# A change to a kernel

A Trainium2 kernel in Tile for eight cores. Each change is traced through the code before it is run; then its result is given, and at the end why.

## The inputs

From the reference program:

~~~python
kernel_name = 'mk_metaformer_d1_conv_nchw384_r2_755444'
~~~

The reference program's inputs, by name, type and shape, before any split over the cores:

~~~text
x: bfloat16 [16, 192, 32, 32]
L0_conv_weight: bfloat16 [192, 1, 7, 7]
L0_ffn_W1: bfloat16 [768, 192]
L0_ffn_b1: bfloat16 [768]
L0_ffn_W2: bfloat16 [192, 768]
L0_ffn_b2: bfloat16 [192]
~~~

## The kernel

This version passes the check below.

~~~python
import ml_dtypes
import numpy as np
from concourse import mybir, bass
from concourse.expressions import smax, smin
from concourse.libnrt import PhysicalAddress
from concourse.replica_groups import get_dma_mask_from_physical, logical_to_physical_core_id
bf = mybir.dt.bfloat16
f32 = mybir.dt.float32
AF = mybir.ActivationFunctionType
OP = mybir.AluOpType
AX = mybir.AxisListType
G8 = [list(range(8))]
EPS = 1e-5
QB = 128.0
QC = float(np.float32(128.0 - 1e-5))
def input_shard_spec():
    return {}
def _loc(q, node):
    return PhysicalAddress.from_phys(logical_to_physical_core_id(q, node), node_id=node)
def kernel(tc, ins, outs):
    nc = tc.nc
    x, out = ins["x"], outs[0]
    wc, W1, b1, W2, b2 = (ins[k] for k in ("L0_conv_weight", "L0_ffn_W1", "L0_ffn_b1", "L0_ffn_W2", "L0_ffn_b2"))
    h = np.arange(768)
    oh1 = np.zeros((128, 6, 5), np.float32)
    for g in range(5):
        oh1[:, :, g] = (h // 153 == g).astype(np.float32).reshape(6, 128).T
    ohT1 = np.stack([(h // 153 == g).astype(np.float32) for g in range(5)])
    val1 = (h < 765).astype(np.float32).reshape(6, 128).T.copy()
    r2 = np.arange(192)
    oh2 = np.zeros((96, 2, 5), np.float32)
    for g in range(5):
        oh2[:, :, g] = (r2 // 38 == g).astype(np.float32).reshape(2, 96).T
    ohT2 = np.stack([(r2 // 38 == g).astype(np.float32) for g in range(5)])
    val2 = (r2 < 190).astype(np.float32).reshape(2, 96).T.copy()
    ind = np.zeros((112, 14), np.float32)
    for p in range(112):
        ind[p, p % 14] = 1.0
    NB = 128 + 30 + 10 + 14
    pb = np.zeros((128, NB), np.float32)
    pb[:, 0:128] = np.eye(128)
    pb[:, 128:158] = oh1.reshape(128, 30)
    pb[:96, 158:168] = oh2.reshape(96, 10)
    pb[:112, 168:182] = ind
    pk = np.zeros((128, NB + 8), np.float32)
    pk[:, 0:NB] = pb
    pk[:, NB : NB + 6] = val1
    pk[:96, NB + 6 : NB + 8] = val2
    pkT = np.concatenate([ohT1, ohT2], axis=1)
    mk = np.zeros((8, 9), np.float32)
    mk3 = np.zeros((8, 3, 32), np.float32)
    for p in range(8):
        hf = p // 4
        mk[p, 4 * hf : 4 * hf + 4] = 1.0
        mk[p, 8] = 1.0 - hf
        mk3[p, 0, 4 * hf : 4 * hf + 4] = 1.0
        mk3[p, 1, 16:24] = 1.0
        mk3[p, 2, 24:28] = 1.0
    t_pk = nc.inline_tensor(pk, name="tpk")
    t_pkT = nc.inline_tensor(pkT, name="tpkT")
    t_one = nc.inline_tensor(np.ones((14, 3072), ml_dtypes.bfloat16), name="tone")
    t_mk = nc.inline_tensor(mk, name="tmk")
    t_mk3 = nc.inline_tensor(mk3, name="tmk3")
    t_mk2 = nc.inline_tensor(mk3[0, 1:3, 16:32].copy(), name="tmk2")
    wq = nc.dram_tensor("wq_scratch", [192, 27, 8], bf, kind="Internal")
    with (
        tc.sbuf_pool(name="sb", bufs=1) as P1,
        tc.sbuf_pool(name="wk", bufs=2) as P2,
        tc.psum_pool(name="psC", bufs=3) as PC,
        tc.psum_pool(name="psS", bufs=1) as PS,
        tc.psum_pool(name="psM", bufs=4) as PM,
    ):
        def mm():
            return PM.tile([128, 512], f32, name="mm")
        def small():
            return PS.tile([128, 512], f32, name="sm")
        def place(e):
            pid = e.partition_id()
            half = (pid // 4).with_bounds(min_val=0, max_val=1)
            rb = (pid % 4).with_bounds(min_val=0, max_val=3)
            start = smin(smax(8 * rb - 3, 0), 18).with_bounds(min_val=0, max_val=18)
            eoff = (6 + start - 8 * rb).with_bounds(min_val=0, max_val=6)
            return pid, half, start, eoff
        pid_s, half_s, start_s, eoff_s = place(nc.sync)
        pid_g, half_g, start_g, eoff_g = place(nc.gpsimd)
        wt = P1.tile([96, 2, 49], bf, name="wt")
        nc.scalar.dma_start(out=wt[:], in_=wc[:, :, :, :].rearrange("(t p) o i j -> p t (o i j)", t=2))
        pkt = P1.tile([128, NB + 8], f32, name="pkt")
        nc.scalar.dma_start(out=pkt[:], in_=t_pk[:, :])
        nhalf = P1.tile([128, 8], f32, name="nhalf")
        nc.vector.memset(nhalf[:], -0.5)
        dmy = P1.tile([128, 8], f32, name="dmy")
        nc.vector.memset(dmy[:], 1.0)
        nc.scalar.activation(dmy[:], dmy[:], AF.Sqrt)
        base3 = [9 * half_s, 9 * half_s + 3]
        base1 = [2 * half_s + 6, 8 * half_s + 7]
        xr = []
        def load_x(q):
            t = P1.tile([112, 4, 24, 32], bf, name=f"xr{q}")
            xr.append(t)
            for c in range(8):
                for b0, nb, sl in ((base3[q], 3, 0), (base1[q], 1, 3)):
                    src = x[bass.ds(b0, nb), :, bass.ds(start_s, 14), :].rearrange("b (g c) r w -> c r (b g) w", c=8)[c]
                    nc.sync.dma_start(out=t[14 * c : 14 * c + 14, sl : sl + nb].rearrange("p b g w -> p (b g) w"), in_=src)
        load_x(0)
        stg = P1.tile([128, 12288], bf, name="y1")
        w1 = stg[:, 0:1152].rearrange("p (t c) -> p t c", t=6)
        w2 = stg[0:96, 1152:2688].rearrange("p (t c) -> p t c", t=2)
        sg1 = stg[:, 2688:3852].rearrange("p (t c) -> p t c", t=6)
        sg2 = stg[0:96, 3852:5388].rearrange("p (t c) -> p t c", t=2)
        pktT = P1.tile([5, 960], f32, name="pktT")
        xw = [P1.tile([126, 24, 32, 4], bf, name=f"xw{q}") for q in range(2)]
        xh = [P1.tile([126, 24, 38, 4], bf, name=f"xh{q}") for q in range(2)]
        nc.sync.dma_start(out=xw[0][112:126].rearrange("p g w b -> p (g w b)"), in_=t_one[:, :])
        nc.sync.dma_start(out=w1, in_=W1[:, :].rearrange("(t p) c -> p t c", p=128))
        nc.sync.dma_start(out=w2, in_=W2[:, :].rearrange("(t p) c -> p t c", p=96))
        nc.sync.dma_start(out=pktT[:], in_=t_pkT[:, :])
        load_x(1)
        nc.sync.dma_start(out=xw[1][112:126].rearrange("p g w b -> p (g w b)"), in_=t_one[:, :])
        wpad = P1.tile([96, 2, 27, 8], bf, name="wpad")
        nc.vector.memset(wpad[:], 0.0)
        nc.vector.memset(wpad[:, :, 13:14, 7:8], 1.0)
        T = P1.tile([126, 24, 8, 64], bf, name="T")
        nc.gpsimd.memset(xh[0][:, :, 0:3, :], 0.0)
        nc.gpsimd.memset(xh[0][:, :, 35:38, :], 0.0)
        nc.vector.memset(T[0:112, 0:8], 0.0)
        nc.gpsimd.memset(T[0:112, 8:24], 0.0)
        wt4 = wt[:].rearrange("p t (i j) -> p t i j", j=7)
        wa = P1.tile([96, 2, 7, 7], f32, name="wa")
        wb = P1.tile([96, 2, 7, 7], f32, name="wb")
        wc4 = P1.tile([96, 2, 7, 7], f32, name="wc4")
        for i in range(7):
            nc.vector.tensor_tensor(wa[:, :, i, :], wt4[:, :, i, :], wt4[:, :, :, 6 - i], OP.add)
        for i in range(7):
            nc.vector.tensor_copy(wb[:, :, i, :], wa[:, :, :, 6 - i])
        for i in range(7):
            nc.vector.tensor_tensor(wc4[:, :, i, :], wa[:, :, i, :], wb[:, :, :, 6 - i], OP.add)
        nc.vector.tensor_scalar(wpad[:, :, 10:17, 0:7], wc4[:], 0.25, None, OP.mult)
        nc.gpsimd.dma_start(out=wq[:, :, :].rearrange("(t p) e d -> p t (e d)", t=2), in_=wpad[:].rearrange("p t e d -> p t (e d)"))
        s_ = wq[:, bass.ds(eoff_g, 21), :]
        nc.gpsimd.dma_start(out=T[112:126].rearrange("p g c f -> p (g c) f"), in_=bass.AP(tensor=s_.tensor, offset=s_.offset, ap=[[8, 14], [216, 192], [1, 64]]))
        for c in range(8):
            s_ = wq[:, bass.ds(eoff_g, 21), :].rearrange("(g c) e d -> c g (e d)", c=8)[c]
            nc.gpsimd.dma_start(out=T[14 * c : 14 * c + 14, :, c, :], in_=bass.AP(tensor=s_.tensor, offset=s_.offset, ap=[[8, 14], [8 * 216, 24], [1, 64]]))
        nc.gpsimd.memset(xh[1][:, :, 0:3, :], 0.0)
        nc.gpsimd.memset(xh[1][:, :, 35:38, :], 0.0)
        cb = P1.tile([128, NB], bf, name="cb")
        nc.vector.tensor_copy(cb[:], pkt[:, 0:NB])
        idb = cb[:, 0:128]
        idf = pkt[:, 0:128]
        indb = cb[0:112, 168:182]
        ones3 = P1.tile([3, 128], f32, name="ones3")
        nc.vector.memset(ones3[:], 1.0)
        mkt = P1.tile([128, 9], f32, name="mkt")
        mk3t = P1.tile([3, 32], f32, name="mk3t")
        mk2t = P1.tile([2, 16], f32, name="mk2t")
        W1A = P1.tile([96, 768], bf, name="W1A")
        W1B = P1.tile([98, 768], bf, name="W1B")
        W2T = P1.tile([128, 6, 2, 96], bf, name="W2T")
        b2b = P1.tile([96, 2], bf, name="b2b")
        b2c = P1.tile([96, 2], f32, name="b2c")
        with nc.allow_non_contiguous_dma(reason="bias columns"):
            nc.gpsimd.dma_start(out=sg1[:, :, 192:193], in_=b1[:].rearrange("(t p o) -> p t o", p=128, o=1))
            nc.gpsimd.dma_start(out=b2b[:], in_=b2[:].rearrange("(t p) -> p t", p=96))
        nc.gpsimd.dma_start(out=mkt[:], in_=t_mk[bass.ds(pid_g, 1), :].partition_broadcast(128))
        nc.gpsimd.dma_start(out=mk3t[:], in_=t_mk3[bass.ds(pid_g, 1), :, :].rearrange("o p f -> p (o f)"))
        nc.gpsimd.dma_start(out=mk2t[:], in_=t_mk2[:, :])
        xA = P1.tile([96, 8, 256], bf, name="xA")
        xB = P1.tile([98, 8, 256], bf, name="xB")
        NI = [3, 3, 2]
        Gt = [P1.tile([96, 8, 2, n, 256], bf, name=f"G{i}") for i, n in enumerate(NI)]
        NX = [1, 3, 1, 1, 2]
        lg = [P1.tile([n, 1], f32, name=f"lg{k}") for k, n in enumerate(NX)]
        gam = [P1.tile([n, 8], f32, name=f"gam{k}") for k, n in enumerate(NX)]
        with tc.collective(replica_groups=G8, shared_outs=[t[:] for t in gam + Gt], sems=8) as cc, tc.manual_schedule():
            sems = cc.sems
            def send_out(s):
                G = Gt[s]
                src = G[:, 0].rearrange("p h i f -> p (h i f)")
                for arm in tc.SwitchCoreId([mybir.EngineType.Pool], n=128):
                    rank = arm.logical % 8
                    base = arm.logical - rank
                    tgt = _loc(base, arm.node_id_4)
                    if rank != 0:
                        mask = get_dma_mask_from_physical(arm.pa.phys, tgt.phys)
                        dst = G[:, rank].rearrange("p h i f -> p (h i f)")
                        cc.remote_dma(dst, src, remote_sem=sems[5 + s], pid=tgt.pnc, routing_id=tgt.rid, dma_engine_mask=mask)
                    else:
                        n = 0
                        for r in range(1, 8):
                            sp = _loc(base + r, arm.node_id_4)
                            n += bin(get_dma_mask_from_physical(sp.phys, arm.pa.phys)).count("1")
                        cc.wait_inc(sems[5 + s], n, acquire=[G[:]])
                with tc.If(pid_s == 0):
                    for hf in range(2):
                        if s < 2:
                            b0 = 9 * hf + 3 * s
                            o = out[b0 : b0 + 3]
                        else:
                            o = out[6:8] if hf == 0 else out[8:16:7]
                        for i in range(NI[s]):
                            for hh in range(2):
                                nc.sync.dma_start(out=o[i, 96 * hh : 96 * hh + 96].rearrange("c (b r) w -> c b (r w)", b=4), in_=G[:, 4 * hf : 4 * hf + 4, hh, i, :])
            def exch_send(k, pmx, P):
                n = NX[k]
                tp = small()
                nc.tensor.transpose(tp[0:n, 0:P], pmx, idf[0:P, 0:P])
                nc.vector.tensor_reduce(lg[k][:], tp[0:n, 0:P], AX.X, OP.max)
                return cc.remote_dma_broadcast_einops(gam[k][:], lg[k][:], remote_sem=sems[k], repeat="R p c -> S p (R c)")
            def exch_recv(k, inc, name):
                n = NX[k]
                cc.wait_inc(sems[k], inc, acquire=[gam[k][:]])
                gm = P2.tile([3, 4, 8], f32, name="gm")
                bp = small()
                if n == 1:
                    nc.vector.tensor_tensor(gm[0:1, 0], gam[k][:], mkt[0:1, 0:8], OP.mult)
                    nb, no = 8, 1
                elif n == 3:
                    nc.vector.tensor_tensor(gm[:], gam[k][:].unsqueeze(1).to_broadcast([3, 4, 8]), mk3t[:].rearrange("p (a b) -> p a b", b=8), OP.mult)
                    nb, no = 32, 2
                else:
                    nc.vector.tensor_tensor(gm[0:2, 0:2], gam[k][:].unsqueeze(1).to_broadcast([2, 2, 8]), mk2t[:].rearrange("p (a b) -> p a b", b=8), OP.mult)
                    nb, no = 16, 1
                nc.tensor.matmul(bp[:, 0:nb], lhsT=ones3[0:n, :], rhs=gm[0:n, 0 : nb // 8].rearrange("p a b -> p (a b)"), start=True, stop=True)
                gx = P2.tile([128, 2], f32, name="gx")
                nc.vector.tensor_reduce(gx[:, 0:no], bp[:, 0:nb].rearrange("p (o f) -> p o f", o=no), AX.X, OP.max)
                ga = P2.tile([128, 2], f32, name="ga")
                nc.vector.tensor_scalar(ga[:, 0:no], gx[:, 0:no], EPS, 1.0 / QB, OP.add, OP.mult)
                gb = P2.tile([128, 2], f32, name="gb")
                nc.vector.scalar_tensor_tensor(gb[:, 0:no], gx[:, 0:no], 1.0 / QC, ga[:, 0:no], OP.mult, OP.max)
                sc = P1.tile([128, 2], f32, name="sc" + name)
                nc.vector.reciprocal(sc[:, 0:no], gb[:, 0:no])
                return sc
            fr = {}
            def front_a(q):
                xsq = P1.tile([112, 24, 32, 4], bf, name="xsq")
                nc.scalar.activation(xsq[:].rearrange("p g w b -> p b g w"), xr[q][:], AF.Square)
                xo = xw[q][0:112].rearrange("p g w b -> p b g w")
                nc.vector.tensor_copy(xo[:, :, 0:16], xr[q][:, :, 0:16])
                nc.gpsimd.tensor_copy(xo[:, :, 16:24], xr[q][:, :, 16:24])
                fr[q] = xsq
            def front_b(q):
                xwf = xw[q][:].rearrange("p g w b -> p g (w b)")
                xsf = fr[q][:].rearrange("p g w b -> p g (w b)")
                ps = small()
                for g in range(24):
                    nc.tensor.matmul(ps[:, 0:14], lhsT=xwf[0:112, g, :], rhs=indb, start=(g == 0), stop=(g == 23))
                for g in range(24):
                    nc.tensor.matmul(ps[:, 16:30], lhsT=xsf[:, g, :], rhs=indb, start=(g == 0), stop=(g == 23))
                fr[q] = ps
            def front_c(q):
                ps = fr[q]
                m = P2.tile([128, 14], f32, name="m")
                nc.vector.tensor_scalar(m[:], ps[:, 0:14], 1.0 / 192, None, OP.mult)
                m2 = P2.tile([128, 14], f32, name="m2")
                nc.vector.tensor_tensor(m2[:], m[:], m[:], OP.mult)
                v = P2.tile([128, 14], f32, name="v")
                nc.vector.scalar_tensor_tensor(v[:], ps[:, 16:30], 1.0 / 192, m2[:], OP.mult, OP.subtract)
                v2 = P2.tile([128, 14], f32, name="v2")
                nc.vector.tensor_scalar(v2[:], v[:], 0.0, 1e-6, OP.max, OP.add)
                sd = P2.tile([128, 14], f32, name="sd")
                nc.scalar.activation(sd[:], v2[:], AF.Sqrt)
                r = P2.tile([128, 14], f32, name="r")
                nc.vector.reciprocal(r[:], sd[:])
                rb = P2.tile([128, 126], bf, name="rb")
                nc.vector.tensor_copy(rb[:, 0:112].rearrange("p (a b) -> p a b", b=14), r[:].unsqueeze(1).to_broadcast([128, 8, 14]))
                nc.vector.scalar_tensor_tensor(rb[:, 112:126], m[:], -1.0, r[:], OP.mult, OP.mult)
                fr[q] = rb
            def front_d(q):
                pr = small()
                nc.tensor.matmul(pr[0:126, 0:128], lhsT=fr[q][:], rhs=idb, start=True, stop=True)
                RM = P2.tile([126, 1, 128], bf, name="RM")
                nc.scalar.copy(RM[:, 0], pr[0:126, 0:128])
                xwf = xw[q][:].rearrange("p g w b -> p g (w b)")
                xhf = xh[q][:].rearrange("p g w b -> p g (w b)")
                for h_ in range(2):
                    gs_ = slice(12 * h_, 12 * h_ + 12)
                    nc.vector.tensor_tensor(xhf[:, gs_, 12:140], xwf[:, gs_], RM[:].to_broadcast([126, 12, 128]), OP.mult)
            tt = P1.tile([128, 2, 8, 194], bf, name="tt")
            def conv(q, b):
                xwf = xw[q][:].rearrange("p g w b -> p g (w b)")
                xhf = xh[q][:].rearrange("p g w b -> p g (w b)")
                pc = PC.tile([128, 512], f32, name="pc")
                for g in range(8 * b, 8 * b + 8):
                    o = pc[:, (g % 8) * 64 : (g % 8) * 64 + 64]
                    Tg = T[:, g].rearrange("p c (o d) -> p c o d", d=8)
                    for d in range(8):
                        if d < 7:
                            l, rr = xhf[:, g, 4 * d : 4 * d + 128], Tg[:, :, :, d]
                        else:
                            l, rr = xwf[0:112, g, :], Tg[0:112, :, :, d]
                        nc.tensor.matmul(o, lhsT=l, rhs=rr, start=(d == 0), stop=(d == 7))
                nc.scalar.copy(tt[:, q, :, 64 * b : 64 * b + 64], pc[:].rearrange("p (k r) -> p r k", r=8))
            def ln2_a(q):
                st = P2.tile([128, 8, 6], f32, name="st")
                mv = P2.tile([128, 8, 2], f32, name="mv")
                for rw in range(8):
                    nc.vector.bn_stats(st[:, rw, :], tt[:, q, rw, 0:192])
                for rw in range(8):
                    nc.vector.bn_aggr(mv[:, rw, :], st[:, rw, :])
                ve = P2.tile([128, 8], f32, name="ve")
                nc.vector.tensor_scalar(ve[:], mv[:, :, 1], 1e-5, None, OP.add)
                rs = P2.tile([128, 8], f32, name="rs")
                nc.gpsimd.tensor_tensor(rs[:], ve[:], nhalf[:], OP.pow)
                nc.vector.tensor_scalar(tt[:, q, :, 193], mv[:, :, 0], -1.0, None, OP.mult)
                nc.vector.tensor_tensor(tt[:, q, :, 192], ve[:], rs[:], OP.mult)
                rsb = P2.tile([128, 8], bf, name="rsb")
                nc.vector.tensor_copy(rsb[:], rs[:])
                dg = P2.tile([128, 8, 128], bf, name="dg")
                nc.vector.tensor_tensor(dg[:], idb.unsqueeze(1).to_broadcast([128, 8, 128]), rsb[:].unsqueeze(2).to_broadcast([128, 8, 128]), OP.mult)
                fr[q] = dg
            def ln2_b(q):
                dg = fr[q]
                for rh in range(2):
                    for hh in range(2):
                        P, xo = (96, xA) if hh == 0 else (98, xB)
                        dst = xo[:, 4 * q : 4 * q + 4].rearrange("p b (r w) -> p r b w", r=8)
                        pt = mm()
                        for j in range(4):
                            r_ = 4 * rh + j
                            nc.tensor.matmul(pt[0:P, 128 * j : 128 * j + 128], lhsT=tt[:, q, 7 - r_, 96 * hh : 96 * hh + P], rhs=dg[:, 7 - r_].rearrange("p (w b) -> p b w", b=4), start=True, stop=True)
                        i_ = pt[0:P].rearrange("p (r b w) -> p r b w", r=4, b=4)
                        if hh == 0:
                            nc.scalar.copy(dst[:, 4 * rh : 4 * rh + 4], i_)
                        else:
                            nc.vector.tensor_copy(dst[:, 4 * rh : 4 * rh + 4], i_)
            y1s = []
            mxs = P1.tile([128, 2, 4], f32, name="mxs")
            mxp = P1.tile([128, 2, 2, 4], f32, name="mxp")
            def ffn1(q):
                y1v = y1s[q]
                for bk in range(2):
                    ra = xA[:, 4 * q + 2 * bk : 4 * q + 2 * bk + 2, :].rearrange("p b f -> p (b f)")
                    rb_ = xB[:, 4 * q + 2 * bk : 4 * q + 2 * bk + 2, :].rearrange("p b f -> p (b f)")
                    for t in range(6):
                        py = mm()
                        nc.tensor.matmul(py[:], lhsT=W1A[:, 128 * t : 128 * t + 128], rhs=ra, start=True, stop=False)
                        nc.tensor.matmul(py[:], lhsT=W1B[:, 128 * t : 128 * t + 128], rhs=rb_, start=False, stop=True)
                        nc.scalar.copy(y1v[:, t, 512 * bk : 512 * bk + 512], py[:])
                        if t % 3 == 2:
                            th = t // 3
                            nc.vector.tensor_reduce(mxp[:, q, th, 2 * bk : 2 * bk + 2], y1v[:, 3 * th : 3 * th + 3, 512 * bk : 512 * bk + 512].rearrange("p t (b f) -> p b t f", b=2), AX.XY, OP.max, apply_absolute_value=True)
                nc.vector.tensor_tensor(mxs[:, q], mxp[:, q, 0], mxp[:, q, 1], OP.max)
            SETS = [[(0, 0, 2, 0), (0, 2, 1, 2)], [(1, 0, 2, 0), (1, 2, 1, 2)], [(0, 3, 1, 0), (1, 3, 1, 1)]]
            def ffn2(s, sc):
                G = Gt[s]
                for q, b0, nb, gi in SETS[s]:
                    f0, n = 256 * b0, 256 * nb
                    hv = y1s[q][:, :, f0 : f0 + n]
                    nc.scalar.activation(hv, hv, AF.Gelu, scale=sc)
                    for hh in range(2):
                        p2 = mm()
                        for k in range(6):
                            nc.tensor.matmul(p2[0:96, 0:n], lhsT=W2T[:, k, hh, :], rhs=y1s[q][:, k, f0 : f0 + n], start=(k == 0), stop=(k == 5))
                        nc.scalar.activation(G[:, 0, hh, gi : gi + nb, :], p2[0:96, 0:n].rearrange("p (b f) -> p b f", b=nb), AF.Identity, bias=b2c[:, hh : hh + 1])
                ni = NI[s]
                pmx = P2.tile([128, 3], f32, name="pmx")
                if s < 2:
                    nc.vector.tensor_reduce(pmx[0:96, 0:1], G[:, 0], AX.XYZ, OP.max, apply_absolute_value=True)
                    return exch_send(2 + s, pmx[0:96, 0:1], 96)
                nc.vector.tensor_reduce(pmx[0:96, 0:2], G[:, 0].rearrange("p h i f -> p i h f"), AX.XY, OP.max, apply_absolute_value=True)
                return exch_send(4, pmx[0:96, 0:2], 96)
            idp = idb.rearrange("p (w b) -> p b w", b=4)
            def final(s, sc):
                G = Gt[s]
                for q, b0, nb, gi in SETS[s]:
                    for hh in range(2):
                        tf = mm()
                        tfv = tf[0:96, 0 : 256 * nb].rearrange("p (b r w) -> p r b w", b=nb, r=8)
                        for r_ in range(8):
                            nc.tensor.matmul(tfv[:, r_], lhsT=tt[:, q, 7 - r_, 96 * hh : 96 * hh + 96], rhs=idp[:, b0 : b0 + nb], start=True, stop=True)
                        g_ = G[:, 0, hh, gi : gi + nb, :]
                        nc.vector.scalar_tensor_tensor(g_, g_, sc if q == 0 or s < 2 else sc2z[0:96, 0:1], tf[0:96, 0 : 256 * nb].rearrange("p (b f) -> p b f", b=nb), OP.mult, OP.add)
                send_out(s)
            gs = P1.tile([5, 4], f32, name="gs")
            nm = P1.tile([128, 8], f32, name="nm")
            rsum = P1.tile([128, 6], f32, name="rsum")
            def weights_a():
                pm = small()
                for t in range(6):
                    nc.tensor.matmul(pm[0:5, 0:192], lhsT=cb[:, 128 + 5 * t : 133 + 5 * t], rhs=w1[:, t, :], start=(t == 0), stop=(t == 5))
                nc.vector.tensor_reduce(gs[:, 0:1], pm[0:5, 0:192], AX.X, OP.add)
                pm = small()
                for j in range(4):
                    t, f = j // 2, j % 2
                    nc.tensor.matmul(pm[0:5, 0:384], lhsT=cb[0:96, 158 + 5 * t : 163 + 5 * t], rhs=w2[:, t, 384 * f : 384 * f + 384], start=(j == 0), stop=(j == 3))
                nc.vector.tensor_reduce(gs[:, 1:2], pm[0:5, 0:384], AX.X, OP.add)
                nc.vector.tensor_scalar(gs[:, 2:3], gs[:, 0:1], -1.0 / (153 * 192), None, OP.mult)
                nc.vector.tensor_scalar(gs[:, 3:4], gs[:, 1:2], -1.0 / (38 * 768), None, OP.mult)
            def weights_b():
                pm = small()
                for t in range(6):
                    nc.tensor.matmul(pm[:, t : t + 1], lhsT=pktT[:, 128 * t : 128 * t + 128], rhs=gs[:, 2:3], start=True, stop=True)
                for t in range(2):
                    nc.tensor.matmul(pm[0:96, 6 + t : 7 + t], lhsT=pktT[:, 768 + 96 * t : 864 + 96 * t], rhs=gs[:, 3:4], start=True, stop=True)
                nc.vector.tensor_copy(nm[:, 0:6], pm[:, 0:6])
                nc.vector.tensor_copy(nm[0:96, 6:8], pm[0:96, 6:8])
                nc.vector.tensor_copy(b2c[:], b2b[:])
            def signs1():
                for t in range(6):
                    nc.scalar.activation(sg1[:, t, 0:192], w1[:, t, :], AF.Sign, bias=nm[:, t : t + 1], scale=pkt[:, NB + t : NB + t + 1], accum_out=rsum[:, t : t + 1])
                nc.vector.tensor_copy(sg1[:, :, 193], rsum[:])
            def signs2():
                for t in range(2):
                    nc.scalar.activation(sg2[:, t, :], w2[:, t, :], AF.Sign, bias=nm[0:96, 6 + t : 7 + t], scale=pkt[0:96, NB + 6 + t : NB + 7 + t])
            def w1_t():
                for part in range(2):
                    P, dst = (96, W1A) if part == 0 else (98, W1B)
                    for hf in range(2):
                        pt = mm()
                        for j in range(3):
                            nc.tensor.matmul(pt[0:P, 128 * j : 128 * j + 128], lhsT=sg1[:, 3 * hf + j, 96 * part : 96 * part + P], rhs=idb, start=True, stop=True)
                        nc.vector.tensor_copy(dst[:, 384 * hf : 384 * hf + 384], pt[0:P, 0:384])
            def w2_t():
                for hh in range(2):
                    for hf in range(2):
                        pt = mm()
                        for j in range(3):
                            k = 3 * hf + j
                            nc.tensor.matmul(pt[:, 96 * j : 96 * j + 96], lhsT=sg2[:, hh, 128 * k : 128 * k + 128], rhs=cb[0:96, 0:96], start=True, stop=True)
                        nc.vector.tensor_copy(W2T[:, 3 * hf : 3 * hf + 3, hh, :], pt[:, 0:288].rearrange("p (k f) -> p k f", k=3))
            front_a(0)
            front_b(0)
            front_c(0)
            front_d(0)
            weights_a()
            front_a(1)
            conv(0, 0)
            conv(0, 1)
            front_b(1)
            front_c(1)
            conv(0, 2)
            front_d(1)
            weights_b()
            ln2_a(0)
            signs1()
            signs2()
            conv(1, 0)
            conv(1, 1)
            conv(1, 2)
            w1_t()
            w2_t()
            y1t = P1.tile([128, 12288], bf, name="y1")
            y1s += [y1t[:, 6144 * q : 6144 * q + 6144].rearrange("p (t f) -> p t f", t=6) for q in range(2)]
            ln2_b(0)
            ffn1(0)
            pm0 = P2.tile([128, 3], f32, name="pmx")
            nc.vector.tensor_reduce(pm0[:, 0:1], mxs[:, 0, 0:3], AX.X, OP.max)
            ln2_a(1)
            i0 = exch_send(0, pm0[:, 0:1], 128)
            ln2_b(1)
            ffn1(1)
            pm1 = P2.tile([128, 3], f32, name="pmx")
            nc.vector.tensor_reduce(pm1[:, 0:1], mxs[:, 1, 0:3], AX.X, OP.max)
            nc.vector.tensor_copy(pm1[:, 1:3], mxs[:, :, 3])
            i1 = exch_send(1, pm1[:], 128)
            sA = exch_recv(0, i0, "A")
            j0 = ffn2(0, sA[:, 0:1])
            sB = exch_recv(1, i1, "B")
            j1 = ffn2(1, sB[:, 0:1])
            sC = exch_recv(2, j0, "C")
            final(0, sC[0:96, 0:1])
            j2 = ffn2(2, sB[:, 1:2])
            sD = exch_recv(3, j1, "D")
            final(1, sD[0:96, 0:1])
            sE = exch_recv(4, j2, "E")
            sc2z = P1.tile([128, 1], f32, name="sc2z")
            nc.vector.tensor_tensor(sc2z[:], sE[:, 0:1], mkt[:, 8:9], OP.mult)
            final(2, sE[0:96, 0:1])
~~~

## The check

Each version is built for the chip and then run in the instruction-level simulator with its race detector on. The run must end, and the outputs must be finite and agree with the reference within bounds. A version can fail by a data race, a semaphore race, a deadlock, NaN or inf, wrong values, a read of memory that it has not written, or a refusal by the build. The simulator fills memory that was never written with NaN and refuses most reads of bytes that still belong to an earlier tile. Tile gives a tile its slot at its first write; tiles of one tag take their slots in the order in which the code first writes them, while other ready work may be reordered; a deadlock over slots is found when the kernel is built.

## Change 1, to the kernel above

~~~diff
--- before.py
+++ after.py
@@ -121,10 +121,11 @@
         nc.vector.memset(wpad[:], 0.0)
         nc.vector.memset(wpad[:, :, 13:14, 7:8], 1.0)
         T = P1.tile([126, 24, 8, 64], bf, name="T")
-        nc.gpsimd.memset(xh[0][:, :, 0:3, :], 0.0)
-        nc.gpsimd.memset(xh[0][:, :, 35:38, :], 0.0)
-        nc.vector.memset(T[0:112, 0:8], 0.0)
-        nc.gpsimd.memset(T[0:112, 8:24], 0.0)
+        nc.vector.memset(T[0:112, 0:7], 0.0)
+        nc.gpsimd.memset(T[0:112, 16:24], 0.0)
+        for q in range(2):
+            nc.gpsimd.memset(xh[q][:, :, 0:3, :], 0.0)
+            nc.gpsimd.memset(xh[q][:, :, 35:38, :], 0.0)
         wt4 = wt[:].rearrange("p t (i j) -> p t i j", j=7)
         wa = P1.tile([96, 2, 7, 7], f32, name="wa")
         wb = P1.tile([96, 2, 7, 7], f32, name="wb")
@@ -136,14 +137,14 @@
         for i in range(7):
             nc.vector.tensor_tensor(wc4[:, :, i, :], wa[:, :, i, :], wb[:, :, :, 6 - i], OP.add)
         nc.vector.tensor_scalar(wpad[:, :, 10:17, 0:7], wc4[:], 0.25, None, OP.mult)
-        nc.gpsimd.dma_start(out=wq[:, :, :].rearrange("(t p) e d -> p t (e d)", t=2), in_=wpad[:].rearrange("p t e d -> p t (e d)"))
-        s_ = wq[:, bass.ds(eoff_g, 21), :]
-        nc.gpsimd.dma_start(out=T[112:126].rearrange("p g c f -> p (g c) f"), in_=bass.AP(tensor=s_.tensor, offset=s_.offset, ap=[[8, 14], [216, 192], [1, 64]]))
+        nc.scalar.dma_start(out=wq[:, :, :].rearrange("(t p) e d -> p t (e d)", t=2), in_=wpad[:].rearrange("p t e d -> p t (e d)"))
+        nc.vector.memset(T[0:112, 7:16], 0.0)
+        pid_a, half_a, start_a, eoff_a = place(nc.scalar)
+        s_ = wq[:, bass.ds(eoff_a, 21), :]
+        nc.scalar.dma_start(out=T[112:126].rearrange("p g c f -> p (g c) f"), in_=bass.AP(tensor=s_.tensor, offset=s_.offset, ap=[[8, 14], [216, 192], [1, 64]]))
         for c in range(8):
-            s_ = wq[:, bass.ds(eoff_g, 21), :].rearrange("(g c) e d -> c g (e d)", c=8)[c]
-            nc.gpsimd.dma_start(out=T[14 * c : 14 * c + 14, :, c, :], in_=bass.AP(tensor=s_.tensor, offset=s_.offset, ap=[[8, 14], [8 * 216, 24], [1, 64]]))
-        nc.gpsimd.memset(xh[1][:, :, 0:3, :], 0.0)
-        nc.gpsimd.memset(xh[1][:, :, 35:38, :], 0.0)
+            s_ = wq[:, bass.ds(eoff_a, 21), :].rearrange("(g c) e d -> c g (e d)", c=8)[c]
+            nc.scalar.dma_start(out=T[14 * c : 14 * c + 14, :, c, :], in_=bass.AP(tensor=s_.tensor, offset=s_.offset, ap=[[8, 14], [8 * 216, 24], [1, 64]]))
         cb = P1.tile([128, NB], bf, name="cb")
         nc.vector.tensor_copy(cb[:], pkt[:, 0:NB])
         idb = cb[:, 0:128]
@@ -236,8 +237,7 @@
                 xsq = P1.tile([112, 24, 32, 4], bf, name="xsq")
                 nc.scalar.activation(xsq[:].rearrange("p g w b -> p b g w"), xr[q][:], AF.Square)
                 xo = xw[q][0:112].rearrange("p g w b -> p b g w")
-                nc.vector.tensor_copy(xo[:, :, 0:16], xr[q][:, :, 0:16])
-                nc.gpsimd.tensor_copy(xo[:, :, 16:24], xr[q][:, :, 16:24])
+                nc.vector.tensor_copy(xo, xr[q][:])
                 fr[q] = xsq
             def front_b(q):
                 xwf = xw[q][:].rearrange("p g w b -> p g (w b)")
@@ -342,18 +342,25 @@
                             nc.vector.tensor_reduce(mxp[:, q, th, 2 * bk : 2 * bk + 2], y1v[:, 3 * th : 3 * th + 3, 512 * bk : 512 * bk + 512].rearrange("p t (b f) -> p b t f", b=2), AX.XY, OP.max, apply_absolute_value=True)
                 nc.vector.tensor_tensor(mxs[:, q], mxp[:, q, 0], mxp[:, q, 1], OP.max)
             SETS = [[(0, 0, 2, 0), (0, 2, 1, 2)], [(1, 0, 2, 0), (1, 2, 1, 2)], [(0, 3, 1, 0), (1, 3, 1, 1)]]
-            def ffn2(s, sc):
+            def gelu(s, i, sc):
+                q, b0, nb, gi = SETS[s][i]
+                hv = y1s[q][:, :, 256 * b0 : 256 * (b0 + nb)]
+                nc.scalar.activation(hv, hv, AF.Gelu, scale=sc)
+            def ffn2(s, i):
+                q, b0, nb, gi = SETS[s][i]
+                f0, n = 256 * b0, 256 * nb
+                for hh in range(2):
+                    p2 = mm()
+                    for k in range(6):
+                        nc.tensor.matmul(p2[0:96, 0:n], lhsT=W2T[:, k, hh, :], rhs=y1s[q][:, k, f0 : f0 + n], start=(k == 0), stop=(k == 5))
+                    o = Gt[s][:, 0, hh, gi : gi + nb, :]
+                    p2v = p2[0:96, 0:n].rearrange("p (b f) -> p b f", b=nb)
+                    if hh == 0:
+                        nc.scalar.activation(o, p2v, AF.Identity, bias=b2c[:, hh : hh + 1])
+                    else:
+                        nc.vector.tensor_scalar(o, p2v, b2c[:, hh : hh + 1], None, OP.add)
+            def ymax(s):
                 G = Gt[s]
-                for q, b0, nb, gi in SETS[s]:
-                    f0, n = 256 * b0, 256 * nb
-                    hv = y1s[q][:, :, f0 : f0 + n]
-                    nc.scalar.activation(hv, hv, AF.Gelu, scale=sc)
-                    for hh in range(2):
-                        p2 = mm()
-                        for k in range(6):
-                            nc.tensor.matmul(p2[0:96, 0:n], lhsT=W2T[:, k, hh, :], rhs=y1s[q][:, k, f0 : f0 + n], start=(k == 0), stop=(k == 5))
-                        nc.scalar.activation(G[:, 0, hh, gi : gi + nb, :], p2[0:96, 0:n].rearrange("p (b f) -> p b f", b=nb), AF.Identity, bias=b2c[:, hh : hh + 1])
-                ni = NI[s]
                 pmx = P2.tile([128, 3], f32, name="pmx")
                 if s < 2:
                     nc.vector.tensor_reduce(pmx[0:96, 0:1], G[:, 0], AX.XYZ, OP.max, apply_absolute_value=True)
@@ -421,47 +428,60 @@
                         nc.vector.tensor_copy(W2T[:, 3 * hf : 3 * hf + 3, hh, :], pt[:, 0:288].rearrange("p (k f) -> p k f", k=3))
             front_a(0)
             front_b(0)
+            weights_a()
             front_c(0)
             front_d(0)
-            weights_a()
             front_a(1)
             conv(0, 0)
-            conv(0, 1)
             front_b(1)
             front_c(1)
+            conv(0, 1)
+            front_d(1)
+            nc.scalar.activation(dmy[:], dmy[:], AF.Gelu)
             conv(0, 2)
-            front_d(1)
             weights_b()
             ln2_a(0)
             signs1()
+            conv(1, 0)
             signs2()
-            conv(1, 0)
             conv(1, 1)
             conv(1, 2)
             w1_t()
+            ln2_b(0)
             w2_t()
             y1t = P1.tile([128, 12288], bf, name="y1")
             y1s += [y1t[:, 6144 * q : 6144 * q + 6144].rearrange("p (t f) -> p t f", t=6) for q in range(2)]
-            ln2_b(0)
+            ln2_a(1)
             ffn1(0)
             pm0 = P2.tile([128, 3], f32, name="pmx")
             nc.vector.tensor_reduce(pm0[:, 0:1], mxs[:, 0, 0:3], AX.X, OP.max)
-            ln2_a(1)
+            ln2_b(1)
             i0 = exch_send(0, pm0[:, 0:1], 128)
-            ln2_b(1)
             ffn1(1)
+            sA = exch_recv(0, i0, "A")
             pm1 = P2.tile([128, 3], f32, name="pmx")
             nc.vector.tensor_reduce(pm1[:, 0:1], mxs[:, 1, 0:3], AX.X, OP.max)
             nc.vector.tensor_copy(pm1[:, 1:3], mxs[:, :, 3])
             i1 = exch_send(1, pm1[:], 128)
-            sA = exch_recv(0, i0, "A")
-            j0 = ffn2(0, sA[:, 0:1])
+            gelu(0, 0, sA[:, 0:1])
+            gelu(0, 1, sA[:, 0:1])
+            ffn2(0, 0)
             sB = exch_recv(1, i1, "B")
-            j1 = ffn2(1, sB[:, 0:1])
+            gelu(1, 0, sB[:, 0:1])
+            ffn2(0, 1)
+            j0 = ymax(0)
+            gelu(1, 1, sB[:, 0:1])
+            ffn2(1, 0)
+            gelu(2, 0, sB[:, 1:2])
+            ffn2(1, 1)
             sC = exch_recv(2, j0, "C")
+            j1 = ymax(1)
             final(0, sC[0:96, 0:1])
-            j2 = ffn2(2, sB[:, 1:2])
+            gelu(2, 1, sB[:, 1:2])
+            ffn2(2, 0)
+            ffn2(2, 1)
             sD = exch_recv(3, j1, "D")
+            j2 = ymax(2)
             final(1, sD[0:96, 0:1])
             sE = exch_recv(4, j2, "E")
             sc2z = P1.tile([128, 1], f32, name="sc2z")
~~~

### Trace

1. Hunks in order.
- Memset hunk: zeroing of `T` is split 0:7 and 7:16 on the vector engine and 16:24 on Pool; the `xh[1]` pads move up beside `xh[0]`.
- Weight hunk: the `wq` write and the nine reads into `T` move from the gpsimd queue to the scalar queue, with new names `pid_a` to `eoff_a`.
- `front_a`: one vector copy replaces a vector and a Pool copy into `xw[q]`.
- `ffn2` is split into `gelu`, `ffn2` and `ymax`; the hh=1 evacuation goes to `nc.vector.tensor_scalar`.
- Main sequence: `weights_a()` moves between `front_b(0)` and `front_c(0)`, touching tag `sm` (bufs=1); `front_d(1)`, `ln2_a(1)`, `ln2_b`, `exch_send(0)`, `exch_recv` and the set work are interleaved anew; a dummy Gelu on `dmy` appears. Tags `sm`, `mm`, `pmx`, `dg`, `y1` see new orders.

2. Is all of `T` written? Groups 0..6 by `T[0:112, 0:7]`, 7..15 by `T[0:112, 7:16]`, 16..23 by `T[0:112, 16:24]`: 24 groups. Partitions 112..125 come from the `T[112:126]` DMA. The per-c DMAs write `T[14 * c : 14 * c + 14, :, c, :]` over zeroed bytes, c=0 on rows 0..13, c=4 on 56..69, c=7 on 98..111. All three memsets precede them in the code, so the tracked overlap orders them. The `xh` pads, columns 0:3 and 35:38 for both q, are written once each before `conv`. Covered.

3. Do the moved DMAs keep the order from `wq` write to `wq` read? The Trainium skill's DMA page says two DMAs on one queue are not ordered; the reader must wait for the first one's completion semaphore. The write and reads name the same `wq` handle, and Tile generates the waits from access history; the queue change removes no handle. The scalar engine is an HWDGE issuer, no cast or accumulation occurs (bf to bf), and `eoff_a` comes from `place(nc.scalar)` on that same engine. The largest offset is 6, 6+21=27 rows, within `wq`'s 27. Descriptors: 14 partitions of 192 runs in the whole DMA, far below 65,535 even on one engine. No fault.

4. `front_a`: `xo` is p, b, g, w, shape 112,4,24,32, equal to `xr[q]`. Both are SBUF bf16 and the bytes equal the union of 0:16 and 16:24. Legal.

5. New evacuation: `nc.vector.tensor_scalar(o, p2v, b2c[:, hh : hh + 1], None, OP.add)`. One PSUM tensor input, fp32 [96,1] pointer scalar, SBUF output. `b2c` is written in `weights_b`, before. The value is the same sum as Identity with a bias. Legal.

6. Does each gelu run before its matmul and only once? `gelu(0,0)`, `gelu(0,1)`, `ffn2(0,0)`, `gelu(1,0)`, `ffn2(0,1)`, `ymax(0)`, `gelu(1,1)`, `ffn2(1,0)`, `gelu(2,0)`, `ffn2(1,1)`, later `gelu(2,1)`, `ffn2(2,0)`, `ffn2(2,1)`. All six pairs occur once. `mxs`, the absolute maxima, is complete from `ffn1(0)` and `ffn1(1)` before either in-place gelu range is touched. Column slices differ per set. `ymax(1)` precedes `final(1)`, and `ymax(2)` precedes `final(2)`, which overwrites G. `sc2z` is still assigned before `final(2)`. Values hold.

7. Exchanges: each core sends 0, then receives 0, sends 1, receives 1, sends 2, receives 2, sends 3, and so on; every receive k follows that core's own send k. `final(0)`'s `cc.wait_inc(sems[5 + s], n, ...)` on rank 0 needs peers' `send_out(0)`, which depends only on exchanges 0 to 2, already sent by rank 0. No cross-core cycle. Semaphores are distinct per k.

8. Tag `y1`: `y1t` is first written in `ffn1(0)`; the last readers of `stg` views are `w1_t` and `w2_t`, both earlier in the code. Tag `dg`, bufs=2: the allocations from `ln2_a(0)` and `ln2_a(1)` both fit. `pmx` tiles are each read by the following send. `fr[1]` is replaced by `ln2_a(1)` after `front_d(1)` has used `rb`; `conv(1, 2)` precedes `ln2_a(1)`, so `tt[:, 1]` is filled. Clean.

9. Tag `sm`, pool `psS` with `bufs=1`: one slot. `front_b(0)` does `ps = small()` and writes columns 0:14 and 16:30, then `fr[q] = ps`. Its readers are in `front_c(0)`: `nc.vector.tensor_scalar(m[:], ps[:, 0:14], ...)` and `scalar_tensor_tensor(v[:], ps[:, 16:30], ...)`. Previously `front_c(0)` came directly after. Now `weights_a()` stands between, with `pm = small()` and a first write by matmul `pm[0:5, 0:192]`. Does that write get a slot? The only slot still belongs to `ps`, whose release depends on all its accessors, the two vector reads included.

10. Follow the queues in code order. PE: 48 `front_b(0)` matmuls, then the `weights_a` matmul, held until the vector reads in `front_c(0)` have finished. Vector: first `nc.vector.tensor_reduce(gs[:, 0:1], pm[0:5, 0:192], ...)`, held until the `weights_a` matmul; only behind it the read of `ps` for `m`. The vector engine is strict FIFO by the Trainium skill's tensor engine page. So PE waits for vector and vector waits for PE. The second `pm` in `weights_a` would be blocked behind the first as well.

11. Can reordering break the cycle? If ready work may pass, the `front_c(0)` reads are ready once `ps` is full, could go ahead of the blocked reduce, and would free the slot. The whole sequence sits in `tc.manual_schedule()`, whose name and the hand interleaving here indicate code order being kept. Its implementation is not printed, and the Trainium skill does not say. In every other place the next `small()` follows the previous tile's last reader: `front_b(1)` then `front_c(1)` then `conv(0, 1)` then `front_d(1)`; `tp` and `bp` are read at once. This is the only overlap of two live `sm` tiles in either version, so nothing printed shows such an overlap being resolved.

12. Remaining place: `dmy` Gelu reads the result of its own Sqrt of 1.0, finite, and nothing uses it.

13. Weighing: the data paths, values and exchanges close. The one place left open is two live tiles on a one-slot tag. With code order held, the release of `ps` stands behind an instruction that needs the slot, and the build should report the cycle before simulation. If the schedule may move `front_c(0)`'s reads forward, the version would pass. The forecast is a slot deadlock around `weights_a()`.

Verdict before the run: it deadlocks (chance of passing: 31 in 100).

### Result

The version deadlocked.

~~~text
concourse.bass_interp.DeadlockException: Deadlock detected!
Tile sm_310 (needed by I-311, InstMatmult from kernel.py::388) is waiting for a slot of tag 'sm' (without tag= or offset=, a tile's tag is its name) of pool 'psS' (bufs=1); all of that tag's slots are held by sm_261.
If the tiles on a line above must be live at the same time, raise bufs= for their tag or give some of them another tag.
Core 0, ins I-312, InstMatmult from kernel.py::388 deadlocked waiting for instruction I-311, InstMatmult from kernel.py::388 to start in instruction I-312
Core 0, ins I-313, InstMatmult from kernel.py::388 deadlocked waiting for instruction I-312, InstMatmult from kernel.py::388 to start in instruction I-313
Core 0, ins I-317, InstTensorReduce from kernel.py::389 deadlocked waiting for instruction I-316, InstMatmult from kernel.py::388 to complete in instruction I-317
Core 0, ins I-319, InstMatmult from kernel.py::393 deadlocked waiting for instruction I-311, InstMatmult from kernel.py::388 to start in instruction I-319
Core 0, ins I-319, InstMatmult from kernel.py::393 deadlocked waiting for instruction I-316, InstMatmult from kernel.py::388 to start in instruction I-319
Core 0, ins I-320, InstMatmult from kernel.py::393 deadlocked waiting for instruction I-319, InstMatmult from kernel.py::393 to start in instruction I-320
Core 0, ins I-320, InstMatmult from kernel.py::393 deadlocked waiting for instruction I-311, InstMatmult from kernels/ti
~~~

## Trying a fix

Steps 9 and 10 found it: sm_261 is `ps` of `front_b(0)`, and sm_310 the first `pm` of the moved `weights_a()`, whose matmul I-311 needs the slot. I-317 is the blocked reduce. Both `pm` tiles need a slot outside `psS`; tag `mm` has four, idle there.

~~~diff
--- before.py
+++ after.py
@@ -384,9 +384,9 @@
             rsum = P1.tile([128, 6], f32, name="rsum")
             def weights_a():
-                pm = small()
+                pm = mm()
                 for t in range(6):
                     nc.tensor.matmul(pm[0:5, 0:192], lhsT=cb[:, 128 + 5 * t : 133 + 5 * t], rhs=w1[:, t, :], start=(t == 0), stop=(t == 5))
                 nc.vector.tensor_reduce(gs[:, 0:1], pm[0:5, 0:192], AX.X, OP.add)
-                pm = small()
+                pm = mm()
                 for j in range(4):
                     t, f = j // 2, j % 2
~~~

`weights_a()` then asks nothing of `psS`, so its matmuls and reduces finish while `ps` is live, and the vector queue reaches `front_c(0)`. The next `mm` tiles come in `w1_t()`, long after both `pm` reads. The pools keep 3, 1 and 4 banks, all eight. The remaining `sm` tiles are each read before the next is written. What is left is a fault in the moved DMAs or the new exchange order that the deadlock hid; none was found. Chance of passing: 88 in 100.

The patched version passed the check.

The run confirms that `weights_a()` can stay between `front_b(0)` and `front_c(0)` once its two tiles leave `psS`; the patched version was not run on a chip. It cures the fault and gives up no part of the change. "Both `pm` tiles need a slot outside `psS`" is too strong: calling `weights_a()` after `front_c(0)` would also have freed the slot first. No other `small()` needs mending.

## Why change 1 failed

The rule that decides the case is in the message: tiles of one tag that must be live together need more `bufs` or another tag. `psS` has `bufs=1`, and the three PSUM pools already hold 3, 1 and 4 banks, all eight, so raising `bufs` for `sm` would have taken a bank from another pool, while the tag `mm` had free slots at this point of the call order. Before the change `weights_a()` came after `front_d(0)`, when both vector reads of `ps` in `front_c(0)` stood ahead of it in the code.

On a chip. The build stops while the instructions are being ordered, so no program exists and nothing reaches a chip.

The trace in hindsight. The forecast was right and by the true cause; steps 9 and 10 decided it. Step 11 left open whether ready work could pass. The result settles that the reads in `front_c(0)` did not move forward to free the slot. Step 3 rests on Tile tracking `wq` through a hand-built `bass.AP`, whose tracking is not printed; the patched version keeps those lines and passed in the simulator. The trace named no second fault, and the run of the patched version showed none.

To carry over. When a block that takes a tile from a tag is moved under a manual schedule, look at the tile whose slot it needs (at `bufs=1`, the tag's previous tile) and check that no accessor of it, reader or writer, waits for the block's first write, whether behind an instruction on its own queue or through another engine. Placing every such accessor before that write in code order avoids the cycle seen here.
